# A change to a kernel

A Trainium2 kernel in raw Bass. Each change is traced through the code before it is run; then its result is given, and at the end why.

## The inputs

From the reference program:

~~~python
kernel_name = 'mk_early_fusion_d1_tok_img256_r4_ed6d56'
~~~

The reference program's inputs, by name, type and shape:

~~~text
x: float32 [4, 64, 128, 64]
txt: float32 [4, 32, 64]
L0_tok_W: float32 [64, 1152]
L0_attn_ln1_g: float32 [64]
L0_attn_ln1_b: float32 [64]
L0_attn_qkv_w: float32 [64, 192]
L0_attn_qkv_b: float32 [192]
L0_attn_bias_table: float32 [1023]
L0_attn_scale: float32 []
L0_attn_proj_w: float32 [64, 64]
L0_attn_proj_b: float32 [64]
L0_attn_ln2_g: float32 [64]
L0_attn_ln2_b: float32 [64]
L0_ffn_ln1_w: float32 [64]
L0_ffn_ln2_w: float32 [64]
L0_ffn_wq: float32 [64, 64]
L0_ffn_wk: float32 [32, 64]
L0_ffn_wv: float32 [32, 64]
L0_ffn_wo: float32 [64, 64]
L0_ffn_router_w: float32 [8, 64]
L0_ffn_w1: float32 [8, 170, 64]
L0_ffn_w2: float32 [8, 64, 170]
L0_ffn_w3: float32 [8, 170, 64]
~~~

## The kernel

This version passes the check below. Parts that the changes do not touch are left out, as marked.

~~~python
from contextlib import ExitStack
import concourse.bass as bass
from concourse import mybir
F32 = mybir.dt.float32
BF16 = mybir.dt.bfloat16
ALU = mybir.AluOpType
ACT = mybir.ActivationFunctionType
AX = mybir.AxisListType
B, C, TIME, V = 4, 64, 128, 64
TXT = 32
PATCH, STRIDE = 16, 8
NPATCH = TIME // STRIDE
NFREQ = PATCH // 2 + 1
TOK = V * NPATCH + TXT
P = 128
NT = (TOK + P - 1) // P
FULL = TOK // P
REST = TOK - FULL * P
# ... lines 19 to 37 left out
PARTS = (range(0, CUT), range(CUT, NT))
# ... lines 39 to 52 left out
A1_S = [(0, 384), (384, 768), (768, TOK)]
def a2_s(i):
    n = min(TOK, (i + 1) * P)
# ... lines 56 to 66 left out
    at = [(n + 0.5, 0, n) for n in range(len(main))]
# ... lines 68 to 84 left out
def attention_order(one, two, late=0):
# ... lines 86 to 111 left out
ORDER_END = A2 + Y_MID + MOE + MOE_END
class Plan:
    JOBS = {"tok", "tokT", "qkv1", "proj", "qkv2", "wo", "router", "stack1", "stack2", "T1", "T2"}
    TURNS = {"turn1", "turn2", "turn3", "turn4", "turn5"}
    def __init__(self, order):
        order = sum(order, [])
        self.order, self.names = order, {s[0] for s in order}
        self.first = {}
        self.score, self.exp, self.job, self.used, self.output = {}, {}, {}, {}, {}
        ns = nk = nv = 0
        for at, s in enumerate(order):
            kind, i = s[0], s[1]
            self.first.setdefault(kind, at)
            if kind in ("S1", "S2"):
                self.score[s] = ns
                ns += 1
            if kind in ("E1", "E2"):
                self.exp[s] = nk
                assert nk < PT_RING or nk - PT_RING in self.used, "the ring of exponentials is too short"
                nk += 1
            if kind in ("V1", "V2"):
                nv += 1
                for e in [("E1", i, s[2])] if kind == "V1" else [("E2", i, h, s[2]) for h in range(NH)]:
                    self.used[self.exp[e]] = nv
                self.output[kind, i] = nv
            if kind in self.JOBS:
                self.job[kind, i] = len(self.job)
            if kind in self.TURNS:
                for p in range(2):
                    self.job[kind, p] = len(self.job)
        self.scores, self.exps = ns, nk
    def before(self, a, b):
        return a in self.first and (b not in self.first or self.first[a] < self.first[b])
    def count(self, step, among):
        return 1 + sum(self.before(a, step) for a in among if a != step)
CENTER, NORM_X, GAIN_X, SPLIT_X, SPLIT_Y = ("ln1a", "ln2a", "ln3a"), ("ln1b", "ln2b", "ln3b"), ("ln1c", "ln3c"), ("ln1c", "aosplit1"), ("ystart", "aosplit2", "rmsb")
def program(nc, A, out):
    ctx = ExitStack()
    with ctx:
        def sb(name, shape, dt=F32):
            return ctx.enter_context(nc.sbuf_tensor(name, shape, dt))
        sems = []
        def sem(name):
            s = ctx.enter_context(nc.semaphore(name))
            sems.append(s)
            return s
        bank = [ctx.enter_context(nc.psum_tensor(f"bank{i}", [P, 512], F32)) for i in range(8)]
        bankb = [b[:, :].bitcast(BF16) for b in bank]
        const = sb("const", [P, NCONST])
        ident = const[:, K_ID:K_ID + P]
        identb = sb("identb", [P, P], BF16)
        flipb = sb("flipb", [P, P], BF16)
        mask_s = sb("mask_s", [P, P], BF16)
        mask_t = sb("mask_t", [P, P], BF16)
        par = sb("par", [P, NPAR])
        scale = sb("scale", [P, 1])
        dft = sb("dft", [2 * NFREQ, PATCH])
        w_tok = sb("w_tok", [P, HALF, 2, C])
        wa_hi, wa_lo = sb("wa_hi", [P, 256], BF16), sb("wa_lo", [P, 256], BF16)
        wt_hi, wt_lo = sb("wt_hi", [P, NWT * P], BF16), sb("wt_lo", [P, NWT * P], BF16)
        w2s = sb("w2s", [P, NBLK * C])
        rel_hi, rel_lo = sb("rel_hi", [P, BIAS_W], BF16), sb("rel_lo", [P, BIAS_W], BF16)
        xs = sb("xs", [P, NPATCH, HALF, V])
        xpad = sb("xpad", [P, V])
        h_feat = sb("h_feat", [C, V, NPATCH])
        h0, xc, sq, hn = (sb(n, [P, NT, C]) for n in ("h0", "xc", "sq", "hn"))
        stat_x = sb("stat_x", [P, 8, NT])
        hl_x, ht_x = sb("hl_x", [P, NT, P], BF16), sb("ht_x", [P, TOK], BF16)
        qkv = sb("qkv", [P, NT, 192])
        ql = sb("ql", [P, NT, P], BF16)
# ... lines 182 to 189 stand in the diff
        stat_y = sb("stat_y", [P, 8, NT])
        hl_y, ht_y = sb("hl_y", [P, NT, P], BF16), sb("ht_y", [P, TOK], BF16)
        ht_m = sb("ht_m", [P, TOK], BF16)
        qkv_y = sb("qkv_y", [P, NT, P])
        ao_y, hn_y = qkv_y[:, :, 0:C], qkv_y[:, :, C:2 * C]
        rope = sb("rope", [P, 2, NT, 96])
        fqb = sb("fqb", [P, NT, 4, FS], BF16)
        fkb = sb("fkb", [P, NT, 2, FS], BF16)
        fq, fqm = sb("fq", [P, 2, TOK], BF16), sb("fqm", [P, 2, TOK], BF16)
        fk = sb("fk", [P, 2, TOK], BF16)
        vf = sb("vf", [P, NT, NKV, 32])
        ot = sb("ot", [P, P])
        gate_l, gate_p, gate_e, gate_m, gate_w = (sb(n, [P, NT, NE]) for n in ("gate_l", "gate_p", "gate_e", "gate_m", "gate_w"))
        gate_s = sb("gate_s", [P, 6, NT])
        silu = sb("silu", [P, 3, CW])
        gated, gsum = sb("gated", [P, NE * C]), sb("gsum", [P, C])
        hid = sb("hid", [P, 2, NC, CW])
        pmax, pmax1 = sb("pmax", [P, 2, 4, 4]), sb("pmax1", [P, 2, 3])
        rmax1, rec1 = sb("rmax1", [P, NT]), sb("rec1", [P, 1])
        rmax = sb("rmax", [P, NT, 4])
        rec = sb("rec", [P, 4])
        pt = sb("pt", [P, PT_RING, 512])
        hidf = hid[:, :, :, :].rearrange("p s a b -> p (s a b)")
        w_raw = hidf[0:2 * NFREQ, 0:C * C].rearrange("p (o c) -> p o c", o=C)
        nat = hidf[:, C * C:C * C + NWT * P].rearrange("p (k c) -> p k c", k=NWT)
        ptf = pt[:, :, :].rearrange("p a b -> p (a b)")
        c2 = ptf[0:C, 0:ROWS]
        c2b = ptf[0:C, ROWS:ROWS + NBLK * P].rearrange("p (k c) -> p k c", k=NBLK)
        used = ROWS + NBLK * P
        rel = ptf[:, used:used + BIAS_W]
        w_a = ptf[:, used + BIAS_W:used + BIAS_W + 256]
        ext = nc.dram_tensor("bias_ext", (1, BIAS_LEN), F32, kind="Internal").ap()
        def par_b(off, n=C, tiles=NT, np_=P):
            return par[0:np_, off:off + n].unsqueeze(1).to_broadcast([np_, tiles, n])
        def per_token(ap, n):
            return ap.unsqueeze(2).to_broadcast([ap.shape[0], ap.shape[1], n])
        def load_x(sp, b, s):
            v = A["x"][b].rearrange("c (u j q) v -> j c u (q v)", j=2, q=HALF)
            for j in range(2):
                sp.dma_start(xs[64 * j:64 * j + 64, :, :, :].rearrange("p u q v -> p u (q v)"),
                             v[j]).then_inc(s, 16)
                sp.dma_start(xpad[64 * j:64 * j + 64, :], A["x"][b][:, TIME - 1, :]).then_inc(s, 16)
        s_const, s_w, s_par, s_nat, s_c2, s_ext = (sem(n) for n in (
            "s_const", "s_w", "s_par", "s_nat", "s_c2", "s_ext"))
        s_rel, s_cast, s_zero, s_c2b = sem("s_rel"), sem("s_cast"), sem("s_zero"), sem("s_c2b")
        s_tokw, s_tokc, s_trn, s_hi, s_lo, s_wa = (sem(n) for n in (
            "s_tokw", "s_tokc", "s_trn", "s_hi", "s_lo", "s_wa"))
        wt_banks = [range(a, min(a + 4, NWT)) for a in range(0, NWT, 4)]
        w2_banks = [range(a, min(a + 8, NBLK)) for a in range(0, NBLK, 8)]
        def nat_rows(k):
            return {W_QKV2: P, W_WO: C, W_ROUTER: NE}.get(k) or rows_of((k - W_ONE) % NC)
        s_txt, s_xload, s_out = sem("s_txt"), sem("s_xload"), sem("s_out")
        s_dve, s_pool = sem("s_dve"), sem("s_pool")
        s_job = sem("s_job")
        s_taken = [sem("s_taken0"), sem("s_taken1")]
        s_early = sem("s_early")
        s_cent, s_sq_x, s_sq_y = sem("s_cent"), sem("s_sq_x"), sem("s_sq_y")
        s_norm_x, s_rstd_x, s_gain_x, s_hi_x, s_hl_x, s_h0, s_h1, s_xl = (sem(n) for n in (
            "s_norm_x", "s_rstd_x", "s_gain_x", "s_hi_x", "s_hl_x", "s_h0", "s_h1", "s_xl"))
        s_norm_y, s_rstd_y, s_gain_y, s_hi_y, s_hl_y, s_base = (sem(n) for n in (
            "s_norm_y", "s_rstd_y", "s_gain_y", "s_hi_y", "s_hl_y", "s_base"))
        s_qk_hi, s_qk_lo, s_fqk_hi, s_fqk_lo = (sem(n) for n in ("s_qk_hi", "s_qk_lo", "s_fqk_hi", "s_fqk_lo"))
        s_rot, s_rope = sem("s_rot"), sem("s_rope")
        s_sc, s_red, s_st, s_exp, s_used = (sem(n) for n in ("s_sc", "s_red", "s_st", "s_exp", "s_used"))
        s_max1, s_mrow1, s_ao1 = (sem(n) for n in ("s_max1", "s_mrow1", "s_ao1"))
        s_max2, s_mrow2, s_ot, s_oT, s_ao2 = (sem(n) for n in ("s_max2", "s_mrow2", "s_ot", "s_oT", "s_ao2"))
        s_logit, s_gexp, s_ab, s_silu, s_u, s_w2, s_res = (sem(n) for n in (
            "s_logit", "s_gexp", "s_ab", "s_silu", "s_u", "s_w2", "s_res"))
        def chunk_cols(t):
            return t * CW, min((t + 1) * CW, TOK)
        def run_pass(plan, by, b_tok):
# ... lines 261 to 267 left out
            with nc.Block() as block:
# ... lines 269 to 302 left out
                def _(pe):
# ... lines 304 to 330 left out
                    def tok(g):
# ... lines 332 to 336 left out
                        for q in range(HALF):
                            dst = o[:, :].rearrange("p (u v) -> p u v", v=V) if g < 2 else o[:, 0:V]
                            src = xs[:, 8 * g:8 * g + 8, q, :] if g < 2 else xpad[:, :]
                            last = nc.tensor.matmul(dst, w_tok[:, q, :, :].rearrange("p l o -> p (l o)"), src,
# ... lines 341 to 358 left out
                    def project(name, k, tiles, turned, ht, w_hi, w_lo, cols):
# ... lines 360 to 364 left out
                        for n, i in enumerate(tiles):
                            w = tokens(i)
                            dst = o[0:w, n * cols:(n + 1) * cols]
                            nc.tensor.matmul(dst, ht[:, P * i:P * i + w], w_hi, start=True, stop=False)
                            last = nc.tensor.matmul(dst, ht[:, P * i:P * i + w], w_lo, start=False, stop=True)
                        last.then_inc(s_job, 1)
                    def stack(name, k, src, rows):
                        _, o = job(name, k)
                        for n, i in enumerate(PARTS[k % 2]):
                            w = tokens(i)
                            last = nc.tensor.transpose(o[0:rows, P * n:P * n + w], src(i)[0:w], identb[0:w, 0:w])
                        last.then_inc(s_job, 1)
                    def stack1(k):
                        pe.wait_ge(s_qk_hi, 2)
                        pe.wait_ge(s_qk_lo, 1)
                        src, rows = ((ql, P), (ka, P), (kb, C + 2))[k // 2]
                        stack("stack1", k, lambda i: src[:, i, :], rows)
# ... lines 382 to 394 left out
                    def S1(i, n):
# ... lines 396 to 399 left out
                        dst = score_bank(plan.score["S1", i, n])
                        bend = min(k1, q0 + w)
                        nc.tensor.matmul(dst[0:w, 0:k1 - k0], qt[:, q0:q0 + w], kt1[:, k0:k1], start=True, stop=False)
                        last = nc.tensor.matmul(dst[0:w, 0:k1 - k0], qt[0:C, q0:q0 + w], kt2[0:C, k0:k1],
                                                start=False, stop=(bend <= k0))
                        if bend > k0:
                            y = BIAS_W - P - q0 + k0
                            for r in (rel_hi, rel_lo):
                                last = nc.tensor.matmul(dst[0:w, 0:bend - k0], flipb[:, 0:w], r[:, y:y + bend - k0],
# ... lines 409 to 414 left out
                    def E1(i, n):
                        taken(pe, "T1", i)
                        w, q0, dst = tokens(i), P * i, exp_bank(plan.exp["E1", i, n])
                        for jj, j in enumerate(a1_k(i)[n]):
                            kw, o = tokens(j), dst[0:tokens(j), w * jj:w * jj + w]
                            nc.tensor.matmul(o, kt1[:, P * j:P * j + kw], qt[:, q0:q0 + w], start=True, stop=False)
                            last = nc.tensor.matmul(o, kt2[:, P * j:P * j + kw], qm[:, q0:q0 + w],
# ... lines 422 to 439 left out
                    def S2(i, h, n):
# ... lines 441 to 444 left out
                        dst, diag = score_bank(plan.score["S2", i, h, n]), n == len(a2_s(i)) - 1
                        last = nc.tensor.matmul(dst[0:w, 0:k1 - k0], fq[:, h // 2, q0:q0 + w], fk[:, h % 2, k0:k1],
                                                start=True, stop=not diag)
                        if diag:
                            last = nc.tensor.matmul(dst[0:w, q0 - k0:q0 - k0 + w], identb[0:w, 0:w], mask_s[0:w, 0:w],
# ... lines 450 to 459 left out
                    def E2(i, h, n):
                        taken(pe, "T2", i)
                        w, q0, dst = tokens(i), P * i, exp_bank(plan.exp["E2", i, h, n])
                        for jj, j in enumerate(a2_k(i)[n]):
                            kw, o = tokens(j), dst[0:tokens(j), w * jj:w * jj + w]
# ... lines 465 to 496 left out
                    def up(t, c):
# ... lines 498 to 503 left out
                        for k, first in ((0, W_ONE), (1, W_THREE)):
                            dst = bank[2 * (n % 2) + k][0:r, 0:z - a]
                            nc.tensor.matmul(dst, wt(wt_hi, first + c, r), ht_m[:, a:z], start=True, stop=False)
                            last = nc.tensor.matmul(dst, wt(wt_lo, first + c, r), ht_m[:, a:z], start=False, stop=True)
# ... lines 508 to 511 left out
                    def down_piece(t, m):
                        i, (c, e0, ne, blk) = CHUNK_TILES * t + m // NC, W2B[m % NC]
                        w, dst, r = tokens(i), bank[4 + i % 2], rows_of(c)
# ... lines 515 to 524 left out
                        last = nc.tensor.matmul(dst[0:w, C * e0:C * (e0 + ne)], hid[0:r, t % 2, c, q0:q0 + w],
# ... lines 526 to 544 left out
                                                  wt(wt_hi, W_QKV2, P), wt(wt_lo, W_QKV2, P), P),
                        "wo": lambda k: project("wo", k, (range(FULL), [FULL])[k], "turn4", ht_y,
                                                wt(wt_hi, W_WO, C), wt(wt_lo, W_WO, C), C),
                    }
                    for s in plan.order:
                        if s[0] in steps:
                            steps[s[0]](*s[1:])
                @block.scalar
                def _(act):
                    def job(name, k):
                        n = plan.job[name, k]
                        act.wait_ge(s_job, n + 1)
                        return bank[6 + n % 2], bankb[6 + n % 2], s_taken[n % 2]
                    def load_weights():
                        act.dma_start(const[:, :], A["const"]).then_inc(s_const, 16)
                        for d in range(2):
                            act.dma_start(w_a[64 * d:64 * d + 64, 0:192], A["qkv_w"]).then_inc(s_wa, 16)
                            act.dma_start(w_a[64 * d:64 * d + 64, 192:256], A["proj_w"]).then_inc(s_wa, 16)
                        act.dma_start(c2[:, :].rearrange("c (e h) -> c e h", e=NE), A["w2"].rearrange("e c h -> c e h")).then_inc(s_c2, 16)
                        for d in range(2):
                            cols = slice(64 * d, 64 * d + 64)
                            for h in range(NH):
                                slot = (h % 2) * 2 + h // 2
                                act.dma_start(nat[HD * slot:HD * slot + HD, W_QKV2, cols], A["wq"][HD * h:HD * h + HD, :]).then_inc(s_nat, 16)
                            act.dma_start(nat[64:96, W_QKV2, cols], A["wk"]).then_inc(s_nat, 16)
                            act.dma_start(nat[96:128, W_QKV2, cols], A["wv"]).then_inc(s_nat, 16)
                            act.dma_start(nat[0:C, W_WO, cols], A["wo"]).then_inc(s_nat, 16)
                            act.dma_start(nat[0:NE, W_ROUTER, cols], A["router_w"]).then_inc(s_nat, 16)
                            for first, name in ((W_ONE, "w1"), (W_THREE, "w3")):
                                w = A[name].rearrange("e h c -> (e h) c")
                                act.dma_start(nat[:, first:first + NC - 1, cols],
                                              w[0:(NC - 1) * P, :].rearrange("(k p) c -> p k c", p=P)).then_inc(s_nat, 16)
                                act.dma_start(nat[0:rows_of(NC - 1), first + NC - 1, cols],
                                              w[(NC - 1) * P:, :]).then_inc(s_nat, 16)
                    def weights(n):
                        act.wait_ge(s_trn, n + 1)
                        for k in wt_banks[n]:
                            r = nat_rows(k)
                            last = nc.scalar.copy(wt_hi[:, k * P:k * P + r], bank[n % 4][:, (k % 4) * P:(k % 4) * P + r])
                        last.then_inc(s_hi, 1)
                    def tok(g):
                        if g < 2:
                            o, _, _ = job("tok", g)
                            nc.scalar.copy(h_feat[:, :, 8 * g:8 * g + 8],
                                           o[0:C, :].rearrange("p (u v) -> p v u", v=V)).then_inc(s_early, 1)
                    def hi(src, ready, n, hl, s_hi):
                        if ready is not None:
                            act.wait_ge(ready, n)
                        nc.scalar.copy(hl[:, :, 0:C], src[:, :, :]).then_inc(s_hi, 1)
                    def turn(name, ht):
                        for part, tiles in enumerate(PARTS):
                            _, o, s = job(name, part)
                            c0, n = P * tiles[0], sum(tokens(i) for i in tiles)
                            nc.scalar.copy(ht[:, c0:c0 + n], o[:, 0:n]).then_inc(s, 1)
                    def square(src, ready, n, s):
                        act.wait_ge(ready, n)
                        nc.scalar.activation(sq[:, :, :], src[:, :, :], ACT.Square).then_inc(s, 1)
                    def square_y(_):
                        for k in range(2):
                            taken(act, "wo", k)
                        nc.scalar.activation(sq[:, :, :], x1[:, :, :], ACT.Square).then_inc(s_sq_y, 1)
                    def split1(_):
                        for k in range(5):
                            taken(act, "qkv1", k)
                        nc.scalar.copy(ql[:, :, 0:C], qkv[:, :, 0:C])
                        nc.scalar.copy(ka[:, :, 0:C], qkv[:, :, C:2 * C]).then_inc(s_qk_hi, 1)
                        nc.scalar.copy(qb[:, :, 0:C], qkv[:, :, 0:C])
                        nc.scalar.copy(ka[:, :, C:2 * C], qkv[:, :, C:2 * C])
                        nc.scalar.copy(v1[:, 0:FULL, 0:C], qkv[:, 0:FULL, 2 * C:3 * C])
                        nc.scalar.copy(v1[0:REST, FULL, 0:C], qkv[0:REST, FULL, 2 * C:3 * C]).then_inc(s_qk_hi, 1)
# ... lines 615 to 621 stand in the diff
                    def qkv2(k):
                        o, _, s = job("qkv2", k)
                        if k < 2:
                            nc.scalar.copy(qkv_y[:, 4 * k:4 * k + 4, :], o[:, :].rearrange("p (i n) -> p i n", n=P)).then_inc(s, 1)
                        else:
                            nc.scalar.copy(qkv_y[0:REST, FULL, :], o[0:REST, 0:P]).then_inc(s, 1)
                    def split2(_):
                        act.wait_ge(s_rope, 1)
                        rq = rope[:, 0, :, 0:64].rearrange("p t (h c) -> p t h c", c=HD)
                        rk = rope[:, 0, :, 64:96].rearrange("p t (h c) -> p t h c", c=HD)
                        nc.scalar.copy(fqb[:, :, :, 0:HD], rq)
                        nc.scalar.copy(fkb[:, :, :, 0:HD], rk).then_inc(s_fqk_hi, 1)
                        nc.scalar.copy(fqb[:, :, :, 2 * HD:3 * HD], rq)
                        nc.scalar.copy(fkb[:, :, :, HD:2 * HD], rk)
                        for k in range(3):
                            taken(act, "qkv2", k)
                        vv = qkv_y[:, :, 96:128].rearrange("p t (g c) -> p t g c", g=NKV)
                        nc.scalar.copy(vf[:, 0:FULL, :, 0:HD], vv[:, 0:FULL, :, :])
                        nc.scalar.copy(vf[0:REST, FULL, :, 0:HD], vv[0:REST, FULL, :, :]).then_inc(s_fqk_hi, 1)
                    def stack2(k):
                        if k < 4 and k % 2 == 0:
                            take("stack2", k, fq[:, k // 2, :], P)
                    def exponents(g, keys, w, scale_):
                        if g >= PT_RING:
                            act.wait_ge(s_used, plan.used[g - PT_RING])
                        act.wait_ge(s_st, g + 1)
                        kw, m = tokens(keys[-1]), len(keys)
                        nc.scalar.activation(pt[0:kw, g % PT_RING, 0:m * w], bank[2 + g % 2][0:kw, 0:m * w], ACT.Exp,
                                             scale=scale_).then_inc(s_exp, 1)
# ... lines 651 to 657 stand in the diff
                        nc.scalar.copy(fqm[:, :, P * i:P * i + w],
                                       o[:, 0:2 * P].rearrange("p (r q) -> p r q", q=P)[:, :, 0:w]).then_inc(s, 1)
                    def V2(i, n):
                        if n < len(a2_k(i)) - 1:
                            return
                        w = tokens(i)
                        act.wait_ge(s_used, plan.output["V2", i])
                        if i >= 1:
                            act.wait_ge(s_oT, i)
                        nc.scalar.copy(ot[:, 0:w], bank[4][:, 0:w]).then_inc(s_ot, 1)
                    def router(_):
                        act.wait_ge(s_logit, 3)
                        nc.scalar.activation(gate_e[:, :, :], gate_l[:, :, :], ACT.Exp).then_inc(s_gexp, 1)
                    def up(t, c):
                        n, r, (a, z) = t * NC + c, rows_of(c), chunk_cols(t)
                        act.wait_ge(s_ab, n + 1)
                        if n >= 3:
                            act.wait_ge(s_u, n - 2)
                        nc.scalar.activation(silu[0:r, n % 3, 0:z - a], bank[2 * (n % 2)][0:r, 0:z - a],
                                             ACT.Silu).then_inc(s_silu, 1)
                    steps = {
                        "tok": tok, "split1": split1, "stack1": stack1, "qkv2": qkv2, "split2": split2, "stack2": stack2,
                        "T1": T1, "T2": T2, "V2": V2, "router": router, "up": up,
                        "wt": weights, "rmsa": square_y,
                        "ln1b": lambda _: square(xc, s_cent, plan.count("ln1a", CENTER), s_sq_x),
                        "ln2b": lambda _: square(xc, s_cent, plan.count("ln2a", CENTER), s_sq_x),
                        "ln3b": lambda _: square(xc, s_cent, plan.count("ln3a", CENTER), s_sq_x),
                        "ln1c": lambda _: hi(hn, s_gain_x, plan.count("ln1c", GAIN_X), hl_x, s_hi_x),
                        "aosplit1": lambda _: hi(ao_x, s_ao1, NT, hl_x, s_hi_x),
                        "ystart": lambda _: hi(hn, s_gain_x, plan.count("ln3c", GAIN_X), hl_y, s_hi_y),
                        "aosplit2": lambda _: hi(ao_y, s_ao2, NT, hl_y, s_hi_y),
                        "rmsb": lambda _: hi(hn_y, s_gain_y, 1, hl_y, s_hi_y),
                        "turn1": lambda _: turn("turn1", ht_x), "turn2": lambda _: turn("turn2", ht_x),
                        "turn3": lambda _: turn("turn3", ht_y), "turn4": lambda _: turn("turn4", ht_y),
                        "turn5": lambda _: turn("turn5", ht_m),
                        "E1": lambda i, n: exponents(plan.exp["E1", i, n], a1_k(i)[n], tokens(i), 1.0),
                        "E2": lambda i, h, n: exponents(plan.exp["E2", i, h, n], a2_k(i)[n], tokens(i), float(HD) ** -0.5),
                    }
                    if is_first:
                        load_weights()
                    for s in plan.order:
                        if s[0] in steps:
                            steps[s[0]](*s[1:])
                @block.gpsimd
                def _(pool):
                    count = [0]
                    def link(ins):
                        count[0] += 1
                        ins.then_inc(s_pool, 1)
                        pool.wait_ge(s_pool, count[0])
                    def rstd(stat, k, n, dst):
                        half = const[:, K_HALF:K_HALF + 1].unsqueeze(1).to_broadcast([P, n, NT])
                        return nc.gpsimd.tensor_tensor(stat[:, dst:dst + n, :], stat[:, k:k + n, :], half, ALU.pow)
                    def lo(src, hl, s_hi, n, s_hl):
                        pool.wait_ge(s_hi, n)
                        nc.gpsimd.tensor_tensor(hl[:, :, C:P], src[:, :, :], hl[:, :, 0:C], ALU.subtract).then_inc(s_hl, 1)
                    def set_up():
                        for t in (h0, x1, qkv, qkv_y, gate_l, qb):
# ... lines 716 to 721 stand in the diff
                            nc.gpsimd.memset(v, 0.0).then_inc(s_zero, 1)
                        pool.wait_ge(s_zero, 3)
                        for v, at in both:
                            nc.gpsimd.memset(v[:, :, at:at + 1], 1.0)
                            nc.gpsimd.memset(v[:, :, at + 1:at + 2], -1.0)
                        nc.gpsimd.memset(v1[:, :, C:C + 1], 1.0)
                        nc.gpsimd.memset(vf[:, :, :, HD:HD + 1], 1.0)
                        nc.gpsimd.memset(vf[:, :, :, HD + 1:32], 0.0)
                        nc.gpsimd.memset(c2b[:, :, :], 0.0).then_inc(s_zero, 1)
                    def w2_blocks_(_):
                        pool.wait_ge(s_zero, 4)
                        pool.wait_ge(s_c2, 16)
                        for c, e0, ne, blk in W2B:
                            for e in range(e0, e0 + ne):
                                a, z = max(c * P, e * HID), min(c * P + rows_of(c), (e + 1) * HID)
                                last = nc.gpsimd.tensor_copy(c2b[:, blk + e - e0, a - c * P:z - c * P], c2[:, a:z])
                        last.then_inc(s_c2b, 1)
                    def max_row(mx, hi_, lo_, s_mrow):
                        link(nc.gpsimd.tensor_scalar(hi_, mx, -1.0, None, ALU.mult))
                        nc.gpsimd.tensor_tensor(lo_, mx, hi_, ALU.add).then_inc(s_mrow, 1)
                    def S1(i, n):
                        if n == len(A1_S) - 1:
                            w = tokens(i)
                            pool.wait_ge(s_max1, i + 1)
                            max_row(rmax1[0:w, i:i + 1], qb[0:w, i, C:C + 1], qb[0:w, i, C + 1:C + 2], s_mrow1)
                    def S2(i, h, n):
                        if h == NH - 1 and n == len(a2_s(i)) - 1:
                            w, m = tokens(i), 3 * HD
                            pool.wait_ge(s_max2, i + 1)
                            max_row(rmax[0:w, i, :], fqb[0:w, i, :, m], fqb[0:w, i, :, m + 1], s_mrow2)
                    def ln1b(_):
                        if is_first:
                            pool.wait_ge(s_const, 16)
                        gain("ln1a", G1)
                        pool.wait_ge(s_norm_x, plan.count("ln1b", NORM_X))
                        rstd(stat_x, 3, 1, 6).then_inc(s_rstd_x, 1)
                    def split1(_):
                        pool.wait_ge(s_qk_hi, 1)
                        nc.gpsimd.tensor_tensor(ql[:, :, C:P], qkv[:, :, 0:C], ql[:, :, 0:C], ALU.subtract)
                        nc.gpsimd.tensor_tensor(kb[:, :, 0:C], qkv[:, :, C:P], ka[:, :, 0:C], ALU.subtract).then_inc(s_qk_lo, 1)
                    def gain(name, off):
                        pool.wait_ge(s_cent, plan.count(name, CENTER))
                        nc.gpsimd.tensor_tensor(hn[:, :, :], xc[:, :, :], par_b(off), ALU.mult)
                    def proj(k):
                        t, w = (slice(0, FULL), P) if k == 0 else (slice(FULL, NT), REST)
                        nc.gpsimd.tensor_tensor(h0[0:w, t, :], h0[0:w, t, :], par_b(B2, C, t.stop - t.start, w), ALU.add).then_inc(s_h0, 1)
                    def ln2b(_):
                        gain("ln2a", G2)
                        pool.wait_ge(s_norm_x, plan.count("ln2b", NORM_X))
                        rstd(stat_x, 3, 1, 6).then_inc(s_rstd_x, 1)
                    def ln3b(_):
                        gain("ln3a", FW1)
                        pool.wait_ge(s_norm_x, plan.count("ln3b", NORM_X))
                        link(rstd(stat_x, 3, 2, 6))
                        nc.gpsimd.tensor_tensor(stat_x[:, 5, :], stat_x[:, 6, :], stat_x[:, 7, :], ALU.mult).then_inc(s_rstd_x, 1)
                        nc.gpsimd.tensor_tensor(xl[:, :, :], xc[:, :, :], per_token(stat_x[:, 6, :], C), ALU.mult).then_inc(s_xl, 1)
                    def rope_(_):
                        for k in range(3):
                            taken(pool, "qkv2", k)
                        nc.gpsimd.memset(fqb[:, :, :, 3 * HD:3 * HD + 2], 0.0)
                        qk = qkv_y[:, :, 0:96].rearrange("p t (h c) -> p t h c", c=HD)
                        rot = rope[:, 1, :, :].rearrange("p t (h c) -> p t h c", c=HD)
                        sin = const[:, K_SIN:K_SIN + NT * HD].rearrange("p (t c) -> p t c", c=HD)
                        for a, z in ((0, HD // 2), (HD // 2, HD)):
                            o = HD // 2 - a
                            last = nc.gpsimd.tensor_tensor(rot[:, :, :, a:z], qk[:, :, :, o:o + HD // 2],
                                                           sin[:, :, a:z].unsqueeze(2).to_broadcast([P, NT, 6, HD // 2]), ALU.mult)
                        last.then_inc(s_rot, 1)
                    def split2(_):
                        pool.wait_ge(s_fqk_hi, 1)
# ... lines 792 to 820 left out
                def _(dve):
# ... lines 822 to 838 left out
                    def fold(_):
                        dve.wait_ge(s_tokw, 1)
                        src = bank[4][:, :].rearrange("p (o l j q) -> p j q l o", l=2, j=2, q=HALF)
                        for j in range(2):
                            dst = w_tok[64 * j:64 * j + 64, :, :, :].rearrange("p q l (o two) -> p two q l o", two=2)
                            for odd in range(2):
                                for late in range(2):
                                    last = nc.vector.tensor_copy(dst[:, odd, :, late, :], src[64 * odd:64 * odd + 64, j, :, late, :])
                        last.then_inc(s_tokc, 1)
                        dve.wait_ge(s_const, 16)
                        for dst, off in ((identb, K_ID), (flipb, K_FLIP), (mask_s, K_MS), (mask_t, K_MT)):
                            nc.vector.tensor_copy(dst[:, :], const[:, off:off + P])
                    def first_weights(_):
                        dve.wait_ge(s_wa, 64)
                        nc.vector.tensor_copy(wa_hi[:, :], w_a[:, :]).then_inc(s_cast, 1)
                        dve.wait_ge(s_cast, 1)
                        nc.vector.tensor_tensor(wa_lo[:, :], w_a[:, :], wa_hi[:, :], ALU.subtract).then_inc(s_cast, 1)
                    def relative_bias(_):
                        dve.wait_ge(s_rel, 16)
                        nc.vector.tensor_scalar(rel[:, 0:BIAS_W - 1], rel[:, 0:BIAS_W - 1], rel[:, BIAS_W - 1:BIAS_W], None,
                                                ALU.subtract).then_inc(s_cast, 1)
                        dve.wait_ge(s_cast, 3)
                        nc.vector.memset(rel[:, BIAS_W - 1:BIAS_W], 0.0).then_inc(s_cast, 1)
                        dve.wait_ge(s_cast, 4)
                        nc.vector.tensor_copy(rel_hi[:, :], rel[:, :]).then_inc(s_cast, 1)
                        dve.wait_ge(s_cast, 5)
                        nc.vector.tensor_tensor(rel_lo[:, :], rel[:, :], rel_hi[:, :], ALU.subtract)
                    def weights(n):
                        dve.wait_ge(s_hi, n + 1)
                        for k in wt_banks[n]:
                            r = nat_rows(k)
                            last = nc.vector.tensor_tensor(wt_lo[:, k * P:k * P + r], bank[n % 4][:, (k % 4) * P:(k % 4) * P + r],
                                                           wt_hi[:, k * P:k * P + r], ALU.subtract)
                        last.then_inc(s_lo, 1)
                    def w2_weights(n):
                        dve.wait_ge(s_trn, len(wt_banks) + n + 1)
                        ks = w2_banks[n]
                        nc.vector.tensor_copy(w2s[:, ks[0] * C:ks[0] * C + len(ks) * C], bank[3 + n][:, 0:len(ks) * C])
                    def tok(g):
                        n0, n1, u0 = ((0, 7, 1), (7, 15, 0), (15, 16, 0))[g]
                        o, _, s = job("tok", g)
                        dve.wait_ge(s_early, min(g, 1) + 1)
                        late = o[C:P, :].rearrange("p (u v) -> p v u", v=V)[:, :, u0:u0 + n1 - n0]
                        nc.vector.tensor_tensor(h_feat[:, :, n0:n1], late, h_feat[:, :, n0:n1], ALU.add).then_inc(s, 1)
                    def tokT(_):
                        o, _, s = job("tokT", 0)
                        nc.vector.tensor_copy(h0[:, 0:FULL, :], o[:, :].rearrange("p (i c) -> p i c", c=C)).then_inc(s, 1)
                    def apply_x(name, row):
                        dve.wait_ge(s_rstd_x, plan.count(name, NORM_X))
                        link(nc.vector.tensor_tensor(hn[:, :, :], hn[:, :, :], per_token(stat_x[:, row, :], C), ALU.mult))
                    def ln1a(_):
                        taken(dve, "tokT", 0)
                        dve.wait_ge(s_txt, 16)
                        if is_first:
                            dve.wait_ge(s_zero, 1)
                            dve.wait_ge(s_par, 16 * 9)
                        if has_end:
                            dve.wait_ge(s_xl, 1)
                        center(h0)
                    def ln1b(_):
                        mean_square(stat_x, s_sq_x, plan.count("ln1b", NORM_X))
                        nc.vector.tensor_scalar(stat_x[:, 3, :], stat_x[:, 2, :], 1.0 + LN_EPS, LN_EPS * LN_EPS,
                                                ALU.mult, ALU.add).then_inc(s_norm_x, 1)
                    def ln1c(_):
                        apply_x("ln1b", 6)
                        nc.vector.tensor_tensor(hn[:, :, :], hn[:, :, :], par_b(B1), ALU.add).then_inc(s_gain_x, 1)
                    def qkv1(k):
                        o, _, s = job("qkv1", k)
                        n, w = (2, P) if k < 4 else (1, REST)
                        nc.vector.tensor_tensor(qkv[0:w, 2 * k:2 * k + n, :], o[0:w, 0:192 * n].rearrange("p (i n) -> p i n", n=192),
                                                par_b(BQKV, 192, n, w), ALU.add).then_inc(s, 1)
# ... lines 910 to 916 stand in the diff
                    def stack2(k):
                        if k < 4:
                            if k % 2:
                                take("stack2", k, fq[:, k // 2, :], P)
                            return
                        _, o, s = job("stack2", k)
                        c0, n = P * PARTS[k % 2][0], sum(tokens(i) for i in PARTS[k % 2])
                        for g in range(NKV):
                            last = nc.vector.tensor_copy(fk[FS * g:FS * g + FS, g, c0:c0 + n], o[FS * g:FS * g + FS, 0:n])
                        last.then_inc(s, 1)
                    def reduce_group(g, parts, n, cols):
                        dve.wait_ge(s_sc, g + 1)
                        w = parts.shape[0]
                        nc.vector.tensor_reduce(parts[:, n:n + 1], bank[g % 2][0:w, 0:cols[1] - cols[0]],
                                                AX.X, ALU.max).then_inc(s_red, 1)
                    def S1(i, n):
                        w, g = tokens(i), plan.score["S1", i, n]
                        reduce_group(g, pmax1[0:w, i % 2, :], n, A1_S[n])
                        if n == len(A1_S) - 1:
                            dve.wait_ge(s_red, g + 1)
                            nc.vector.tensor_reduce(rmax1[0:w, i:i + 1], pmax1[0:w, i % 2, :], AX.X, ALU.max).then_inc(s_max1, 1)
                    def O1(i):
                        w = tokens(i)
                        dve.wait_ge(s_used, plan.output["V1", i])
                        link(nc.vector.reciprocal(rec1[0:w, 0:1], bank[5][0:w, C:C + 1]))
                        nc.vector.tensor_scalar(ao_x[0:w, i, :], bank[5][0:w, 0:C], rec1[0:w, 0:1], scale[0:w, 0:1],
                                                ALU.mult, ALU.mult).then_inc(s_ao1, 1)
                    def S2(i, h, n):
                        w, g, m = tokens(i), plan.score["S2", i, h, n], len(a2_s(i))
                        reduce_group(g, pmax[0:w, i % 2, h, :], n, a2_s(i)[n])
                        if h == NH - 1 and n == m - 1:
                            dve.wait_ge(s_red, g + 1)
                            nc.vector.tensor_reduce(rmax[0:w, i, :], pmax[0:w, i % 2, :, 0:m], AX.X, ALU.max).then_inc(s_max2, 1)
                    def O2(i):
                        w = tokens(i)
                        dve.wait_ge(s_oT, i + 1)
                        o = bank[4][0:w, P:2 * P].rearrange("p (h c) -> p h c", c=32)
                        link(nc.vector.reciprocal(rec[0:w, :], o[:, :, HD]))
                        nc.vector.tensor_tensor(ao_y[0:w, i, :].rearrange("p (g r c) -> p r g c", g=2, r=2),
                                                o[:, :, 0:HD].rearrange("p (r g) c -> p r g c", r=2),
                                                rec[0:w, :].rearrange("p (r g) -> p r g", r=2).unsqueeze(3).to_broadcast([w, 2, 2, HD]),
                                                ALU.mult).then_inc(s_ao2, 1)
                    def from_project(name, k, dst, add):
                        o, _, s = job(name, k)
                        if k == 0:
                            nc.vector.tensor_tensor(dst[:, 0:FULL, :], o[:, :].rearrange("p (i c) -> p i c", c=C),
                                                    add[:, 0:FULL, :], ALU.add).then_inc(s, 1)
                        else:
                            nc.vector.tensor_tensor(dst[0:REST, FULL, :], o[0:REST, 0:C], add[0:REST, FULL, :], ALU.add).then_inc(s, 1)
                    def ln2a(_):
                        for k in range(2):
                            taken(dve, "proj", k)
                        center(xt)
                    def ln2b(_):
                        mean_square(stat_x, s_sq_x, plan.count("ln2b", NORM_X))
                        nc.vector.tensor_scalar(stat_x[:, 3, :], stat_x[:, 2, :], LN_EPS, None, ALU.add).then_inc(s_norm_x, 1)
                    def ln2c(_):
                        apply_x("ln2b", 6)
                        dve.wait_ge(s_h0, 2)
                        if has_y:
                            dve.wait_ge(s_base, 1)
                        nc.vector.tensor_tensor(h1[:, :, :], hn[:, :, :], h0[:, :, :], ALU.add).then_inc(s_h1, 1)
                    def ln3a(_):
                        dve.wait_ge(s_h1, 1)
                        center(h1)
                    def ln3b(_):
                        mean_square(stat_x, s_sq_x, plan.count("ln3b", NORM_X))
                        link(nc.vector.tensor_scalar(stat_x[:, 3, :], stat_x[:, 2, :], LN_EPS, None, ALU.add))
                        link(nc.vector.reciprocal(stat_x[:, 4, :], stat_x[:, 3, :]))
                        link(nc.vector.tensor_tensor(stat_x[:, 4, :], stat_x[:, 2, :], stat_x[:, 4, :], ALU.mult))
                        nc.vector.tensor_scalar(stat_x[:, 4, :], stat_x[:, 4, :], RMS_EPS, None, ALU.add).then_inc(s_norm_x, 1)
# ... lines 988 to 1117 left out
def kernel(**inputs):
# ... lines 1119 to 1132 left out
    out = nc.dram_tensor("out_dram", (B, TOK, C), F32, kind="ExternalOutput").ap()
# ... lines 1134 to 1136 left out
~~~

## The check

Each version is built for the chip and then run in the instruction-level simulator with its race detector on. The run must end, and the outputs must be finite and agree with the reference within bounds. A version can fail by a data race, a semaphore race, a deadlock, NaN or inf, wrong values, a read of memory that it has not written, or a refusal by the build. The simulator fills memory that was never written with NaN and refuses most reads of bytes that still belong to an earlier tile. The race detector takes semaphore waits and drains, with what follows from them, as order. Queue order serves between TensorE's matmuls and transposes, except in the row-tile case below; on another engine it does not order a compute instruction's write after an earlier compute instruction's read, whatever the distance. It also counts as data races, when nothing orders them, two engines on one PSUM bank and 32-partition quadrant, reads included; two matmuls from different row tiles of one tiling mode into one bank and quadrant; and two Pool instructions in which different Q7 cores both read or both write the same 16 partitions, the cores being counted from each operand's start partition. A wait on an engine's compute instruction covers its earlier compute instructions. Most reads of SBUF or PSUM bytes last written under another tensor's name are refused, padding included.

## Change 1, to the kernel above

~~~diff
--- before.py
+++ after.py
@@ -182,8 +182,8 @@
         qb = sb("qb", [P, NT, C + 2], BF16)
         ka = sb("ka", [P, NT, P], BF16)
         kb = sb("kb", [P, NT, C + 2], BF16)
-        qt, qm = sb("qt", [P, TOK], BF16), sb("qm", [C + 2, TOK], BF16)
-        kt1, kt2 = sb("kt1", [P, TOK], BF16), sb("kt2", [C + 2, TOK], BF16)
+        qt, qm = sb("qt", [P, TOK], BF16), sb("qm", [P, TOK], BF16)
+        kt1, kt2 = sb("kt1", [P, TOK], BF16), sb("kt2", [P, TOK], BF16)
         v1 = sb("v1", [P, NT, C + 1])
         xt, ao_x = qkv[:, :, 0:C], qkv[:, :, C:2 * C]
         h1, xl, x1, base, res = (sb(n, [P, NT, C]) for n in ("h1", "xl", "x1", "base", "res"))
@@ -615,7 +615,7 @@
                     def take(name, k, dst, rows):
                         _, o, s = job(name, k)
                         c0, n = P * PARTS[k % 2][0], sum(tokens(i) for i in PARTS[k % 2])
-                        nc.scalar.copy(dst[:, c0:c0 + n], o[0:rows, 0:n]).then_inc(s, 1)
+                        nc.scalar.copy(dst[0:rows, c0:c0 + n], o[0:rows, 0:n]).then_inc(s, 1)
                     def stack1(k):
                         if k % 2 == 0:
                             take("stack1", k, (qt, kt1, kt2)[k // 2], (P, P, C + 2)[k // 2])
@@ -651,7 +651,7 @@
                     def T1(i):
                         w = tokens(i)
                         _, o, s = job("T1", i)
-                        nc.scalar.copy(qm[:, P * i:P * i + w], o[0:C + 2, 0:w]).then_inc(s, 1)
+                        nc.scalar.copy(qm[0:C + 2, P * i:P * i + w], o[0:C + 2, 0:w]).then_inc(s, 1)
                     def T2(i):
                         w = tokens(i)
                         _, o, s = job("T2", i)
@@ -716,6 +716,8 @@
                             last = nc.gpsimd.memset(t[:, FULL, :], 0.0)
                         last.then_inc(s_zero, 1)
                         nc.gpsimd.memset(fk[:, :, :], 0.0)
+                        for t in (qm, kt2):
+                            nc.gpsimd.memset(t[:, :], 0.0)
                         nc.gpsimd.memset(fqb[:, :, :, :], 0.0)
                         both = ((kb[:, :, :], C), (fkb[:, :, :, :].rearrange("p t g c -> p (t g) c"), 3 * HD))
                         for v, at in both:
@@ -910,7 +912,7 @@
                     def take(name, k, dst, rows):
                         _, o, s = job(name, k)
                         c0, n = P * PARTS[k % 2][0], sum(tokens(i) for i in PARTS[k % 2])
-                        nc.vector.tensor_copy(dst[:, c0:c0 + n], o[0:rows, 0:n]).then_inc(s, 1)
+                        nc.vector.tensor_copy(dst[0:rows, c0:c0 + n], o[0:rows, 0:n]).then_inc(s, 1)
                     def stack1(k):
                         if k % 2:
                             take("stack1", k, (qt, kt1, kt2)[k // 2], (P, P, C + 2)[k // 2])
~~~

### Trace

1. Hunks in order.
 - Allocation: `qm` and `kt2` go from `[C + 2, TOK]` = [66, 1056] to [128, 1056] bf16; `qt` and `kt1` stay.
 - ACT `take`: the destination becomes `dst[0:rows, ...]`, touching `qt`, `kt1`, `kt2`, `fq`, and banks 6/7 as source.
 - ACT `T1`: the destination becomes `qm[0:C + 2, ...]`.
 - Pool `set_up`: two memsets, over `qm` and `kt2`, sit between the `fk` and `fqb` memsets with no increment.
 - DVE `take`: the same slice change as ACT.

2. Shapes. TOK = 64·16+32 = 1056, NT = 9, FULL = 8, REST = 32. `stack1` k=0 calls `take` with rows 128, so `qt[0:128, c0:c0+n]` matches `o[0:128, 0:n]`. For k=4 (ACT) and k=5 (DVE) rows = 66, so `kt2[0:66, ...]` matches `o[0:66, 0:n]`; without the slice the destination would have 128 rows against 66. `stack2` passes `fq[:, k // 2, :]`, a two-dimensional AP of 128 rows, and `[0:128, ...]` leaves it unchanged. In T1, i=8 has w = 32: `qm[0:66, 1024:1056]` against `o[0:66, 0:32]`. Both sides agree everywhere.

3. Space. The allocator reserves a tensor's bytes on all 128 partitions even when it has fewer rows, so 66 rows already cost 2112 bytes per partition. Growth is zero.

4. Which reads grew? In E1, `kt2[:, P * j:P * j + kw]` and `qm[:, q0:q0 + w]` now contract over 128 rows instead of 66. Both operands gained the same rows, so the shapes still match. S1 uses `qt[0:C, ...]` and `kt2[0:C, ...]`, 64 rows each, and is untouched. Any use of either tensor in the left-out lines cannot be checked here.

5. Are rows 66..127 written before E1 reads them? The memset is `t[:, :]`: all 128 partitions and all 1056 columns, including the last tile's 1024..1055. The value is 0.0 on both sides, so each extra product is 0·0. Nothing printed writes those rows later, so a second pass still finds zeros. No NaN can enter through either operand, and the sum stays the old one.

6. Can the memset land after a useful write and erase it? For `kt2`, the first writer is ACT `take("stack1", 4, ...)`, after `act.wait_ge(s_job, n + 1)`. The PE job behind it began with `pe.wait_ge(s_qk_lo, 1)`. That count comes from Pool's `split1`, on `kb ... .then_inc(s_qk_lo, 1)`, and Pool writes `kb` there after `set_up` has cleared and filled it. A wait on that Pool instruction covers the earlier Pool memsets. The chain is memset, `s_qk_lo`, PE, `s_job`, ACT; for k=5 it ends in DVE through the same `s_job`. This closes the write-after-write question for `kt2`.

7. For `qm`, ACT T1 waits in `job("T1", i)` on a PE transpose that follows PE's stack1 steps, since `qb`'s max columns need the S1 scores, which read `qt` and `kt1`. The PE queue had therefore passed `s_qk_lo` ≥ 1. i=0, i=4 and i=8 all inherit it. The order holds for the first tile and the rest.

8. Is PE's own read of Pool's rows ordered? PE executed the wait on `s_qk_lo` in `stack1` before any E1, which orders the zeros of both tensors ahead of the matmuls. Rows 0..65 of `qm` are covered by `taken(pe, "T1", i)`, and the order that already guarded those of `kt2` is unchanged.

9. Semaphore counts. The new memsets carry no increment. `s_zero` still goes 1 after the first group, 2 and 3 from `both`, 4 from `c2b`; `pool.wait_ge(s_zero, 3)` and `pool.wait_ge(s_zero, 4)` see the same increments. Rebinding `t` in the new loop harms nothing: the first group's `last.then_inc` has already run, and the lines below use `v` and `at`.

10. Pool neighbours. `fk`, `qm`, `kt2` and `fqb` are distinct buffers. Every one of these memsets starts at partition 0, so core k serves the same 16 partitions in each and no two different cores meet. A bf16 memset in SBUF is ordinary Pool work, with no PSUM involved.

11. PE legality. The E1 operands start at partition 0 with K = 128, the same full row tile as the preceding `kt1`/`qt` matmul, so the accumulation into `exp_bank` stays in queue order on one row tile. Output shape and flags are unchanged; TensorE writes PSUM alone, as the Trainium skill's PSUM page requires.

12. Weighing. No fault survived. The riskiest new access is E1's read of rows 66..127 of `kt2` and `qm`, with the zeroing racing the stack1 and T1 copies as its twin; `pe.wait_ge(s_qk_lo, 1)` closes both. The remaining doubt is a left-out use of `kt2` or `qm` that pairs a full slice with a 66-row partner. The forecast is a pass.

Verdict before the run: it passes the check (chance of passing: 94 in 100).

### Result

The version passed the check.

## Why change 1 passed

A near version failed with a data race:

~~~text
RaceCondition: Serialization hazard (Pool instruction with Q7 core 4 writing SBUF partitions 64-79 then Pool instruction with Q7 core 0 writing SBUF partitions 64-79): the earlier instruction is Pool instruction #11 and engine Pool is only synchronized with Pool instructions through #4 when the current instruction issues; two Q7 cores both reading, or both writing, the same 16 SBUF partitions at the same time can corrupt data and hang the Pool engine (seen on trn2 hardware). Make the Pool engine wait for the earlier instruction's completion before it issues the current one.
Earlier instruction:
I-379 :  PL Memset out=[dt.bfloat16@fk_set:[[2112, 128], [1, 2112]]] mode=Const constant=0 
[cut]
~~~

From that version to this one:

~~~diff
--- before.py
+++ after.py
@@ -718,5 +718,5 @@
                         nc.gpsimd.memset(fk[:, :, :], 0.0)
                         for t in (qm, kt2):
-                            nc.gpsimd.memset(t[C:P, :], 0.0)
+                            nc.gpsimd.memset(t[:, :], 0.0)
                         nc.gpsimd.memset(fqb[:, :, :, :], 0.0)
                         both = ((kb[:, :, :], C), (fkb[:, :, :, :].rearrange("p t g c -> p (t g) c"), 3 * HD))
~~~

The delicate place is the new loop in `set_up`, between the `fk` and `fqb` memsets, where no Pool wait stands. The rule comes from the check's text and the message: in a Pool instruction the Q7 cores are counted from the operand's start partition, and two different cores must not both write the same 16 partitions without a wait.

In the near version `t[C:P, :]` starts at partition 64, so core 0 writes partitions 64-79. `nc.gpsimd.memset(fk[:, :, :], 0.0)` starts at 0, so there core 4 writes 64-79. The message names that pair of cores, and its earlier instruction is the `fk_set` memset. The later one is cut, but it is likely the first of the loop, on `qm`. The buffers differ, so no data overlaps; the partitions do.

`nc.gpsimd.memset(t[:, :], 0.0)` starts at 0 like its neighbours, so every core keeps its own 16 partitions. It also fills rows 66 to 127, which the full-height E1 operands now read. Rows 0 to 65 are zeroed too, harmlessly: for `kt2` the copies come after `pe.wait_ge(s_qk_lo, 1)`, reached through `s_job`. The hazard is real on trn2; neither version has a chip run (not run).

The trace in hindsight. The forecast was right, and step 10 decided it: "Every one of these memsets starts at partition 0, so core k serves the same 16 partitions". Step 12 did not rank this first; it named the E1 read and the zeroing race, though the near version shows the start partition was the sharper edge. Step 7 leaned on PE's T1, which is left out, and steps 6 to 8 on the plan's order and the Pool dispatch, also left out; the pass settles those doubts for the simulator, along with unseen uses of `qm` and `kt2`.

To carry over. When a change adds a Pool memset beside other Pool instructions without a wait between them, compare the operands' start partitions, even if the buffers are distinct: a write that starts at 64 next to a write that starts at 0 and covers all 128 partitions puts two Q7 cores on the same 16 partitions.
